# A change to a kernel

A Trainium2 kernel in Tile. Each change is traced through the code before it is run; then its result is given, and at the end why.

## The inputs

From the reference program:

~~~python
kernel_name = 'mk_flamingo_gated_d2_seqx_r4_f7f0a2'
~~~

The reference program's inputs, by name, type and shape:

~~~text
x: float32 [8, 256, 256]
ctx_1024: float32 [8, 120, 256]
mask_Bx1x1xS2_ff0: float32 [8, 1, 1, 120]
g_xattn: float32 [2]
g_ffn: float32 [2]
L0_xattn_Wq: float32 [256, 256]
L0_xattn_bq: float32 [256]
L0_xattn_Wk: float32 [256, 256]
L0_xattn_bk: float32 [256]
L0_xattn_Wv: float32 [256, 256]
L0_xattn_bv: float32 [256]
L0_xattn_Wo: float32 [256, 256]
L0_xattn_bo: float32 [256]
L0_ffn_router_w: float32 [256, 8]
L0_ffn_w_gate: float32 [8, 256, 688]
L0_ffn_w_up: float32 [8, 256, 688]
L0_ffn_w_down: float32 [8, 688, 256]
L1_xattn_Wq: float32 [256, 256]
L1_xattn_bq: float32 [256]
L1_xattn_Wk: float32 [256, 256]
L1_xattn_bk: float32 [256]
L1_xattn_Wv: float32 [256, 256]
L1_xattn_bv: float32 [256]
L1_xattn_Wo: float32 [256, 256]
L1_xattn_bo: float32 [256]
L1_ffn_router_w: float32 [8, 256]
L1_ffn_w1_all: float32 [8, 256, 256]
L1_ffn_w2_all: float32 [8, 256, 256]
~~~

## The kernel

This version passes the check below. Parts that the changes do not touch are left out, as marked.

~~~python
from contextlib import ExitStack
import concourse.bass as bass
import concourse.tile as tile
from concourse import mybir
from concourse.bass import ts
from concourse.masks import make_identity
from concourse._compat import with_exitstack
F32 = mybir.dt.float32
BF16 = mybir.dt.bfloat16
F16 = mybir.dt.float16
F32R = mybir.dt.float32r
I32 = mybir.dt.int32
AF = mybir.ActivationFunctionType
ALU = mybir.AluOpType
AX = mybir.AxisListType
PSUM = bass.MemoryType.PSUM
DRAM = bass.MemoryType.DRAM
PE, SP = mybir.EngineType.PE, mybir.EngineType.SP
P = 128
D = 256
NC = D // P
B, S, SK = 8, 256, 120
H, DH = 16, 16
NT = B * S
NTT = NT // P
TB = S // P
GROUPS = ((0, 1), (2, 3), (4, 5), (6,), (7,))
NG = len(GROUPS)
QH = 4
NHG = H // QH
VW = DH + 1
E = 8
# ... lines 33 to 35 left out
BIG = 3.0e38
ROW = D + 4
SX = SW = 2.0 ** 8
NXA = 7
NQS = 4
QSLOT = (0, 1, 2, 3, 0, 1, 2, 0), (0, 1, 2, 3, 0, 1, 2, 3)
KSLOT = (0, 1, 2, 0), (0, 1, 2, 0)
NVA = 3
NXR = 5
KP = 2 * P
MAGIC = float(0x5F3759DF)
CAP = NT + P
NB = (2 * NT + E * (P - 1)) // P
NL = 2 * NT // P
NPB = E + NB - NL
@with_exitstack
def flamingo_block(ctx, tc, x, ctxT, mask, gates, colb, rowb,
                   wq0, wk0, wv0, wo0, r0, wg0, wu0, wd0,
                   wq1, wk1, wv1, wo1, r1, w11, w21, out):
    nc = tc.nc
    const = ctx.enter_context(tc.tile_pool(name="const", bufs=1))
    dram = ctx.enter_context(tc.tile_pool(name="dram", bufs=1, space=DRAM))
    small = ctx.enter_context(tc.tile_pool(name="small", bufs=2))
    def dtile(shape, dt, name):
        return dram.tile(shape, dt, tag=name, name=name)
    xbuf = [dtile([E * CAP + (NB - NL) * P, ROW], F32, f"xbuf{l}") for l in range(2)]
    ybuf = dtile([2 * NT + NPB * P, D], F32, "ybuf")
    xmid = dtile([NT + P, D], F32, "xmid")
# ... lines 64 to 66 left out
    def tiles_of(buf, b):
        return buf[b * S : (b + 1) * S, :].rearrange("(t p) d -> p t d", p=P)
    colb_sb = const.tile([P, 2, 2, NC], F32, tag="colb", name="colb_sb")
    gates_sb = const.tile([P, 4], F32, tag="gates", name="gates_sb")
    ident = const.tile([P, P], F32, tag="ident", name="ident")
    make_identity(nc, ident)
    identb = const.tile([P, P], BF16, tag="identb", name="identb")
    make_identity(nc, identb)
    ones = const.tile([P, P], BF16, tag="ones", name="ones")
    nc.gpsimd.memset(ones, 1.0)
    tri = const.tile([P, P], BF16, tag="tri", name="tri")
    nc.gpsimd.memset(tri, 1.0)
    nc.gpsimd.affine_select(
        out=tri, in_=tri, pattern=[[1, P]], compare_op=ALU.is_gt,
        fill=0.0, base=0, channel_multiplier=-1,
    )
    def counting(pool, shape, pattern, base, mult, name):
        i = pool.tile(shape, I32, tag=name + "_i", name=name + "_i")
        nc.gpsimd.iota(i, pattern=pattern, base=base, channel_multiplier=mult)
        f = pool.tile(shape, F32, tag=name, name=name)
        nc.vector.tensor_copy(f, i)
        return f
    msum = {}
    for l in range(2):
        for g in range(NG + 1):
            msum[l, g] = const.tile([P, E], BF16, tag=f"msum{l}_{g}", name=f"msum{l}_{g}")
    region = counting(const, [P, E], [[CAP // P, E]], 1, 0, "region")
    for l in range(2):
        nc.vector.tensor_copy(msum[l, 0], region)
    ecol = counting(const, [P, E, E], [[1, E], [0, E]], 0, 0, "ecol")
    jcol = counting(const, [P, E, E], [[0, E], [1, E]], 0, 0, "jcol")
    first = const.tile([P, E, E], F32, tag="first", name="first")
    nc.vector.tensor_tensor(first, jcol, ecol, ALU.is_lt)
    upto = const.tile([P, E, E], F32, tag="upto", name="upto")
# ... lines 101 to 105 left out
    tg = const.tile([P, 4], F32, tag="tg", name="tg")
    bq4 = const.tile([P, 2, NC], F32, tag="bq4", name="bq4")
    def weight(pl, src, name, eng):
        w = pl.tile([P, NC, src.shape[1]], F32, tag=name, name=name)
        eng.dma_start(w, src.rearrange("(c p) n -> p c n", p=P))
        return w
    def moments(xs, tag, eng):
        n = len(xs) * TB
        mv = small.tile([P, n, 2], F32, tag=f"mv{tag[0]}", name=f"mv_{tag}", bufs=2)
        v = small.tile([P, n], F32, tag="lnv", name=f"lnv_{tag}")
        w = small.tile([P, n], F32, tag="lnw", name=f"lnw_{tag}")
        r = small.tile([P, n], F32, tag=f"rstd{tag[0]}", name=f"rstd_{tag}", bufs=2)
        u = small.tile([P, n], F32, tag="nwt", name=f"nwt_{tag}")
        def stats(k):
            def do():
                for i in range(TB):
                    st = small.tile([P, 6], F32, tag="st", name=f"st_{tag}_{k}_{i}")
                    nc.vector.bn_stats(st, xs[k][:, i, :])
                    nc.vector.bn_aggr(mv[:, k * TB + i, :], st)
            return do
        def guess():
            eng.tensor_scalar(v, mv[:, :, 1], 1e-5, None, ALU.add)
            eng.tensor_scalar(w, v, -0.5, None, ALU.mult)
            nc.vector.tensor_scalar(r.bitcast(I32), v.bitcast(I32), -0.5, MAGIC, ALU.mult, ALU.add)
        def newton():
            eng.tensor_tensor(u, w, r, ALU.mult)
            eng.tensor_tensor(u, u, r, ALU.mult)
            if eng is nc.vector:
                eng.scalar_tensor_tensor(r, u, 1.5, r, ALU.add, ALU.mult)
            else:
                eng.tensor_scalar(u, u, 1.5, None, ALU.add)
                eng.tensor_tensor(r, r, u, ALU.mult)
        return mv, r, [stats(k) for k in range(len(xs))], [guess, newton, newton, newton]
    QK = 6 * DH
    def attention(l, prepare, source, spread, groups, spare=([], [])):
        KM = QK + 3 if l == 0 else QK
        KT = KM + 3
        with ExitStack() as st:
            def pool(name, bufs, **kw):
                return st.enter_context(
                    tc.tile_pool(name=f"{name}{l}", bufs=bufs, reuse_waits="tile", **kw)
                )
# ... lines 148 to 154 left out
            def stacks(given, tag, which, cols):
                new = [
                    att.tile([P, H, cols], BF16, tag=f"{tag}{i}", name=f"{tag}{l}_{i}")
                    for i in range(max(which) + 1 - len(given))
                ]
                return [(new + given)[i] for i in which]
# ... lines 161 to 164 left out
            if l == 0:
                for b in range(max(QSLOT[0]) + 1):
                    (nc.gpsimd if b else nc.vector).memset(
                        qst[b][QK:KT].rearrange("p h q -> p (h q)").bitcast(F32), ONES)
            for p in range(max(KSLOT[l]) + 1):
                (nc.gpsimd if p else nc.vector).memset(
                    kst[p][QK:KT].rearrange("p h q -> p (h q)").bitcast(F32), ONES)
            xas, mom, tr, qv, probs_, avs, cxs, mxs, nms = {}, {}, {}, {}, {}, {}, {}, {}, {}
            rt = router(l, rw, act, tp, sps)
            plan = []
            def at(when, what, *args):
                plan.append((when, len(plan), lambda: what(*args)))
            def keys(i, p):
                cT, wk = kvsrc[i][:2]
                qv["k", p] = mm.tile([P, NC, 2 * SK], F32, tag="mm", name=f"kps{i}_{p}")
                for c in range(NC):
                    for kc in range(NC):
                        nc.tensor.matmul(
                            qv["k", p][:, c, :], wk[:, kc, ts(c, P)],
                            cT[:, kc, ts(p, 2 * SK)],
                            start=(kc == 0), stop=(kc == NC - 1),
                        )
            def keys_keep(i, p):
                ps = qv.pop(("k", p))
                kr = act.tile([P, NC, S], F32, tag="qr", name=f"kr{i}_{p}", bufs=NQR)
                k4 = kr.rearrange("p c (b k) -> p c b k", k=P)
                for c in range(NC):
                    nc.gpsimd.memset(k4[:, c, :, SK:], 0.0)
                    nc.scalar.activation(
                        k4[:, c, :, :SK], ps[:, c, :].rearrange("p (b k) -> p b k", k=SK),
                        AF.Identity, bias=colb_sb[:, i, 1, c : c + 1],
                    )
                qv["k", p] = kr, act.tile([P, 3, NC, S], BF16, tag="qp", name=f"kp{i}_{p}", bufs=NQR)
            def keys_put(i, p):
                _, kp = qv.pop(("k", p))
                nc.sync.dma_start(
                    kd[i][:, :, ts(p, KP)].rearrange("j (c p) n -> p (j c) n", p=P),
                    kp.rearrange("p j c q -> p (j c) q"),
                )
            def keys_load(i, p):
                k_ = kst[p]
                for r, j in enumerate((0, 1, 2, 0, 1, 0)):
                    nc.sync.dma_start(
                        k_[ts(r, DH)],
                        kd[i][j].rearrange("(h d) n -> d h n", d=DH)[:, :, ts(p, KP)],
                    )
                if i == 0:
                    nc.sync.dma_start(
                        k_[QK:KM], md[:, None, ts(p, KP)].to_broadcast([3, H, KP])
                    )
            vas = {}
            def values(i, b):
                cT, _, wv, bv = kvsrc[i]
                ps = mm.tile([P, 512], F32, tag="mm", name=f"vps{i}_{b}")
                for kc in range(NC):
                    nc.tensor.matmul(
                        ps[:SK, :D], cT[:, kc, ts(b, SK)], wv[:, kc, :],
                        start=(kc == 0), stop=(kc == NC - 1),
                    )
                va = act.tile([SK, H * VW + DH - 1], F32, tag="va", name=f"va{i}_{b}", bufs=NVA)
                nc.gpsimd.memset(va[:, DH : H * VW : VW], 1.0)
                nc.gpsimd.memset(va[:, H * VW :], 0.0)
                vas[b] = ps, va
            def values_keep(i, b):
                ps, va = vas[b]
                nc.vector.tensor_tensor(
                    va[:, : H * VW].rearrange("p (h d) -> p h d", h=H)[:, :, :DH],
                    ps[:SK, :D].rearrange("p (h d) -> p h d", h=H),
                    kvsrc[i][3][:SK].rearrange("p (h d) -> p h d", h=H),
                    ALU.add,
                )
                vas[b] = va
            def norm_load(b):
                xas[b] = source(b, act)
            def norm_stats(g, k):
                if k == 0:
                    eng = nc.vector if g == 0 else nc.gpsimd
                    mom["g", g] = moments([xas[b] for b in groups[g]], f"a{l}_{g}", eng)
                mom["g", g][2][k]()
            def norm_newton(g, j):
                mv, r, _, todo = mom["g", g]
                todo[j]()
                for k, b in enumerate(groups[g]):
                    mom[b] = mv[:, ts(k, TB)], r[:, ts(k, TB)]
            def norm_apply(b):
                mv, r = mom.pop(b)
                tr[b] = act.tile([P, TB, D], F32, tag="xn", name=f"xn{l}_{b}", bufs=1)
                for i in range(TB):
                    nc.vector.tensor_scalar(
                        tr[b][:, i, :], xas[b][:, i, :], mv[:, i, 0:1], r[:, i : i + 1],
                        ALU.subtract, ALU.mult,
                    )
                nc.gpsimd.tensor_tensor(
                    xas[b], xas[b], bo[:, None, :].to_broadcast([P, TB, D]), ALU.add
                )
            def norm_turn(b):
                xn = tr.pop(b)
                tr[b] = tp.tile([P, NC, S], F32, tag="tp", name=f"lnT{l}_{b}")
                for i in range(TB):
                    for c in range(NC):
                        nc.tensor.transpose(tr[b][:, c, ts(i, P)], xn[:, i, ts(c, P)], ident)
            def norm_keep(b):
                xnT = act.tile([P, NC, S], F32, tag="xnT", name=f"xnT{l}_{b}", bufs=2)
                nc.scalar.copy(xnT, tr.pop(b))
                tr[b] = xnT
            def query(b, c):
                if c == 0:
                    qv[b] = mm.tile([P, NC, S], F32, tag="mm", name=f"qps{l}_{b}")
                for kc in range(NC):
                    nc.tensor.matmul(
                        qv[b][:, c, :], wq[:, kc, ts(c, P)], tr[b][:, kc, :],
                        start=(kc == 0), stop=(kc == NC - 1),
                    )
            def query_keep(b):
                ps = qv.pop(b)
                del tr[b]
                qr = act.tile([P, NC, S], F32, tag="qr", name=f"qr{l}_{b}", bufs=NQR)
                for c in range(NC):
                    nc.scalar.activation(
                        qr[:, c, :], ps[:, c, :], AF.Identity,
                        bias=bq4[:, l, c : c + 1], scale=1.0 / DH ** 0.5,
                    )
                qv[b] = qr, act.tile([P, 3, NC, S], BF16, tag="qp", name=f"qp{l}_{b}", bufs=NQR)
            def split(b, j):
                qr, qp = qv[b]
                nc.scalar.copy(qp[:, j], qr)
                nc.gpsimd.tensor_tensor(qr if j == 0 else qp[:, 2], qr, qp[:, j], ALU.subtract)
            def query_put(b):
                _, qp = qv.pop(b)
                nc.sync.dma_start(
                    qd[b % len(qd)].rearrange("j (c p) q -> p (j c) q", p=P),
                    qp.rearrange("p j c q -> p (j c) q"),
                )
            def query_stack(b):
                d_, s_ = qd[b % len(qd)], qst[b]
                for i, j in enumerate((0, 0, 0, 1, 1, 2)):
                    nc.sync.dma_start(s_[ts(i, DH)], d_[j].rearrange("(h d) q -> d h q", d=DH))
            def maxima(b, j):
                t, hg = j // NHG, j % NHG
                if j == 0:
                    mxs[b] = small.tile([P, TB, H], F32, tag="mx", name=f"mx{l}_{b}")
                ps = sps.tile([P, 512], F32, tag="s", name=f"s{l}_{b}_{t}_{hg}")
# ... lines 307 to 317 left out
            def maxima_split(b):
                mx = mxs.pop(b)
                nm = small.tile([P, TB, 3, H], BF16, tag="nm", name=f"nm{l}_{b}")
                nr = small.tile([P, TB, H], F32, tag="nr", name=f"nr{l}_{b}")
                nc.vector.tensor_scalar(nm[:, :, 0, :], mx, -1.0, None, ALU.mult)
                nc.vector.scalar_tensor_tensor(nr, mx, -1.0, nm[:, :, 0, :], ALU.mult, ALU.subtract)
                nc.vector.tensor_copy(nm[:, :, 1, :], nr)
                nc.vector.tensor_tensor(nm[:, :, 2, :], nr, nm[:, :, 1, :], ALU.subtract)
                nms[b] = nm
            def maxima_turn(b):
                nm = nms.pop(b)
                nms[b] = tp.tile([3 * H, S], BF16, tag="tp", name=f"nmp{l}_{b}")
                for t in range(TB):
                    nc.tensor.transpose(
                        nms[b][:, ts(t, P)], nm[:, t].rearrange("p j h -> p (j h)"), identb
                    )
            def maxima_stack(b):
                nt = act.tile([3 * H, S], BF16, tag="nmT", name=f"nmT{l}_{b}", bufs=2)
                nc.scalar.copy(nt, nms.pop(b))
                for j in range(3):
                    nc.sync.dma_start(qst[b][KM + j : KM + j + 1], nt[ts(j, H)])
            def probs(b, n):
                pT = act.tile([SK, 2, S], F32, tag="pT", name=f"pT{l}_{b}_{n}", bufs=4)
                ps = stp.tile([P, 2, S], F32, tag="st", name=f"st{l}_{b}_{n}")
                for j in range(2):
                    h = 2 * n + j
                    nc.tensor.matmul(
                        ps[:, j, :], kst[b // 2][:KT, h, ts(b % 2, P)],
                        qst[b][:KT, h, :], start=True, stop=True,
                    )
                nc.scalar.activation(pT, ps[:SK], AF.Exp)
                probs_[b, n] = pT
            def weigh(b, hg):
                if hg % 2 == 0:
                    avs[b, hg // 2] = avp.tile([P, 2, S], F32, tag="av", name=f"av{l}_{b}_{hg}")
                av = avs[b, hg // 2]
                for j in range(QH):
                    h = hg * QH + j
                    nc.tensor.matmul(
                        av[ts(j, 32), hg % 2, :], vas[b][:, h * VW : h * VW + 32],
                        probs_[b, h // 2][:, j % 2, :], start=True, stop=True,
                    )
            def weigh_keep(b, n):
                a = act.tile([P, 2, S], F32, tag="avs", name=f"avs{l}_{b}_{n}", bufs=3)
                nc.scalar.copy(a, avs.pop((b, n)))
                avs[b, n] = a
            def back(b):
                cxs[b] = [tp.tile([P, H, 32], F32, tag="tp", name=f"bk{l}_{b}_{t}") for t in range(TB)]
                for t in range(TB):
                    for hg in range(NHG):
                        nc.tensor.transpose(
                            cxs[b][t][:, ts(hg, QH), :].rearrange("p h d -> p (h d)"),
                            avs[b, hg // 2][:, hg % 2, ts(t, P)], ident,
                        )
                for n in range(2):
                    del avs[b, n]
            def divide(b):
                cx = act.tile([P, TB, H, DH], F32, tag="cx", name=f"cx{l}_{b}", bufs=1)
                for t in range(TB):
                    pt = cxs[b][t]
                    rd = small.tile([P, H, 1], F32, tag="rd", name=f"rd{l}_{b}_{t}")
                    nc.vector.reciprocal(rd, pt[:, :, DH : DH + 1])
                    nc.vector.tensor_tensor(
                        cx[:, t], pt[:, :, 0:DH], rd.to_broadcast([P, H, DH]), ALU.mult
                    )
                cxs[b] = cx
            def turn(b):
                cx = cxs[b].rearrange("p t h d -> p t (h d)")
                cxs[b] = tp.tile([P, NC, S], F32, tag="tp", name=f"ct{l}_{b}")
                for t in range(TB):
                    for c in range(NC):
                        nc.tensor.transpose(cxs[b][:, c, ts(t, P)], cx[:, t, ts(c, P)], ident)
            def turn_keep(b):
                cxT = act.tile([P, NC, S], F32, tag="xnT", name=f"cxT{l}_{b}", bufs=2)
                nc.scalar.copy(cxT, cxs[b])
                cxs[b] = cxT
            def project(b, i):
                if i == 0:
                    cxs[b] = cxs[b], mm.tile([P, TB, D], F32, tag="mm", name=f"ops{l}_{b}")
                cxT, ps = cxs[b]
                for kc in range(NC):
                    nc.tensor.matmul(
                        ps[:, i, :], cxT[:, kc, ts(i, P)], wo[:, kc, :],
                        start=(kc == 0), stop=(kc == NC - 1),
                    )
            def update(b, i):
                _, ps = cxs[b]
                nc.vector.scalar_tensor_tensor(
                    xas[b][:, i, :], ps[:, i, :], tg[:, l : l + 1], xas[b][:, i, :],
                    ALU.mult, ALU.add,
                )
                if i == TB - 1:
                    del cxs[b]
                    if l == 0:
                        nc.sync.dma_start(tiles_of(xmid, b), xas[b])
            def plan_keys(i, p, o, gap):
                at(o, keys, i, p)
                at(o + gap, keys_keep, i, p)
                for j in range(2):
                    at(o + (2 + j) * gap, split, ("k", p), j)
                at(o + 4 * gap, keys_put, i, p)
# ... lines 419 to 428 left out
            for b in range(B):
# ... lines 430 to 442 left out
                for j in range(2 * NHG):
                    at(o - 11 + j, maxima, b, j)
                at(o - 3.5, maxima_split, b)
                at(o - 3, maxima_turn, b)
                at(o - 2.6, maxima_stack, b)
                for n in range(H // 2):
                    at(o + n - 0.5, probs, b, n)
                for hg in range(NHG):
                    at(o + 2 * hg + 2.2, weigh, b, hg)
                at(o + 4.7, weigh_keep, b, 0)
                at(o + 8.7, weigh_keep, b, 1)
                at(o + 10, back, b)
                at(o + 11, divide, b)
                at(o + 12, turn, b)
                at(o + 12.5, turn_keep, b)
                for i in range(TB):
                    at(o + 13.2 + 0.4 * i, project, b, i)
                    at(o + 14 + 0.3 * i, update, b, i)
                for when, what, *args in rt.steps(b, xas):
                    at(o + when, what, *args)
            for when, what, *args in spread(act):
                at(when, what, *args)
            for _, _, do in sorted(plan, key=lambda e: e[:2]):
                do()
    scats = {0: [], 1: []}
    def free(later, earlier, why):
        for e in earlier:
            tc.declare_no_dep(later.ins, e.ins, reason=why)
    class router:
        def __init__(self, l, rw, act, tps, pss):
            self.l, self.rw, self.act, self.tps, self.pss = l, rw, act, tps, pss
            self.logits, self.xrs, self.mom, self.ps = {}, {}, {}, {}
        def steps(self, b, xas):
            g = [n for n in range(NG) if b in GROUPS[n]][0]
            yield 15, self.stats, g, GROUPS[g].index(b), xas
            if b != GROUPS[g][-1]:
                return
            for j in range(4):
                yield 15.3 + 0.3 * j, self.newton, g, j
            for k, b in enumerate(GROUPS[g]):
                yield 16.5 + 3 * k, self.apply, b, xas
                yield 17 + 3 * k, self.turn, b
                yield 17.6 + 3 * k, self.keep, b
                yield 18.2 + 3 * k, self.score, b
                yield 19 + 3 * k, self.score_keep, b
            for j, step in enumerate(self.choose(g)):
                yield 19.2 + 3 * k + 0.15 * j, step
        def place(self, b):
            g = [n for n in range(NG) if b in GROUPS[n]][0]
            return g, (b - GROUPS[g][0]) * TB, len(GROUPS[g]) * TB
        def stats(self, g, k, xas):
            if k == 0:
                self.mom[g] = moments([xas.get(b) for b in GROUPS[g]], f"f{self.l}_{g}", nc.vector)
            self.mom[g][2][k]()
        def newton(self, g, j):
            self.mom[g][3][j]()
        def apply(self, b, xas):
# ... lines 500 to 503 left out
            xr = self.xrs[b] = self.act.tile(
                [P, TB, ROW], F32, tag="xr", name=f"xr{l}_{b}", bufs=NXR - l
            )
            for i in range(TB):
# ... lines 508 to 510 left out
                )
            nc.gpsimd.tensor_copy(xr[:, :, D], token[l][:, ts(b, TB)])
        def turn(self, b):
            self.ps[b] = self.tps.tile([P, NC, S], F32, tag="tp", name=f"fT{self.l}_{b}")
            for i in range(TB):
                for c in range(NC):
                    nc.tensor.transpose(
                        self.ps[b][:, c, ts(i, P)], self.xrs[b][:, i, ts(c, P)], ident
                    )
        def keep(self, b):
            xnT = self.act.tile([P, NC, S], F32, tag="xnT", name=f"xfT{self.l}_{b}", bufs=2)
            nc.scalar.copy(xnT, self.ps[b])
            self.ps[b] = xnT
        def score(self, b):
            xnT = self.ps[b]
            ps = self.pss.tile([P, 512], F32, tag="s", name=f"rps{self.l}_{b}")
            for i in range(TB):
                for kc in range(NC):
                    nc.tensor.matmul(
                        ps[:, ts(i, E)], xnT[:, kc, ts(i, P)], self.rw[:, kc, :],
                        start=(kc == 0), stop=(kc == NC - 1),
                    )
            self.ps[b] = ps
        def score_keep(self, b):
            g, i0, n = self.place(b)
            if i0 == 0:
                self.logits[g] = small.tile([P, n, E], F32, tag="v", name=f"v{self.l}_{g}")
            nc.vector.tensor_copy(
                self.logits[g][:, i0 : i0 + TB, :].rearrange("p t e -> p (t e)"),
                self.ps.pop(b)[:, : TB * E],
            )
        def choose(self, g):
            l, tag = self.l, f"{self.l}_{g}"
            T = len(GROUPS[g]) * TB
            dve, pool = nc.vector, nc.gpsimd
            todo, t = [], {}
            def add(f, *a, **kw):
                todo.append(lambda: f(*[x() if callable(x) else x for x in a], **kw))
            def s(name, *shape, dt=F32):
                def make():
                    t[name] = small.tile([P, *shape], dt, tag=f"{name}{T}", name=f"{name}{tag}")
                todo.append(make)
            def wide(name):
                return lambda: t[name].to_broadcast([P, T, E])
            def tl(name):
                return lambda: t[name]
            def begin():
                t["v"] = self.logits.pop(g)
                for n in ("m1", "sm", "e2", "den", "c0"):
                    t[n] = small.tile([P, T, 1], F32, tag=n, name=f"{n}{tag}")
                for n in ("cnt", "ex"):
                    t[n] = small.tile([P, T, E], F32, tag=n, name=f"{n}{tag}")
                for n in ("gt", "eq"):
                    t[n] = small.tile([P, T, E, E], F32, tag=n, name=f"{n}{tag}", bufs=1)
                for n in ("oh", "po"):
                    t[n] = small.tile([P, 2, T, E], F32, tag=n, name=f"{n}{tag}")
                t["sel"] = small.tile([P, T, E], F32, tag="sel", name=f"sel{tag}")
                t["mb"] = small.tile([P, T, E], BF16, tag="mb", name=f"mb{tag}")
                t["used"] = small.tile([P, E], F32, tag="used", name=f"used{tag}")
                t["meta"] = small.tile([P, T, 3], F32, tag="meta", name=f"meta{tag}")
                t["rows"] = small.tile([P, 2, T, 1], I32, tag="rows", name=f"rows{tag}")
            def vj():
                return t["v"][:, :, None, :].to_broadcast([P, T, E, E])
            def ve():
                return t["v"][:, :, :, None].to_broadcast([P, T, E, E])
            def col(c):
                return lambda: t["meta"][:, :, c : c + 1]
            def oh(k):
                return lambda: t["oh"][:, k]
            todo.append(begin)
            add(dve.tensor_tensor, tl("gt"), vj, ve, ALU.subtract)
            add(dve.scalar_tensor_tensor, tl("eq"), tl("gt"), 0.0,
                lambda: first[:, None].to_broadcast([P, T, E, E]), ALU.is_equal, ALU.mult)
            add(dve.tensor_reduce, tl("m1"), tl("v"), AX.X, ALU.max)
            add(dve.tensor_tensor, tl("ex"), tl("v"), wide("m1"), ALU.subtract)
            add(nc.scalar.activation, tl("ex"), tl("ex"), AF.Exp)
            add(dve.scalar_tensor_tensor, tl("gt"), tl("gt"), 0.0, tl("eq"), ALU.is_gt, ALU.add)
            add(dve.tensor_reduce, tl("cnt"), tl("gt"), AX.X, ALU.add)
            add(dve.tensor_scalar, tl("mb"), tl("cnt"), 1.5, None, ALU.is_lt)
            for k in range(2):
                add(dve.tensor_scalar, oh(k), tl("cnt"), float(k), None, ALU.is_equal)
            def position():
                t["pos"] = self.pss.tile([P, T, E], F32, tag="s", name=f"pos{tag}")
                ps = t["pos"]
                nc.tensor.matmul(ps, tri, t["mb"], start=True, stop=False)
                for d in range(1, T):
                    nc.tensor.matmul(ps[:, d:], ones, t["mb"][:, : T - d], start=False, stop=False)
                nc.tensor.matmul(
                    ps, ones, msum[l, g][:, None, :].to_broadcast([P, T, E]), start=False, stop=True
                )
            todo.append(position)
            add(dve.tensor_tensor, tl("sel"), oh(1), tl("ex"), ALU.mult)
            add(dve.tensor_reduce, tl("e2"), tl("sel"), AX.X, ALU.add)
            for k in range(2):
                add(dve.tensor_tensor, lambda k=k: t["po"][:, k], oh(k), tl("pos"), ALU.mult)
            def row_numbers():
                with nc.allow_low_precision(reason="whole numbers"):
                    dve.tensor_reduce(t["rows"], t["po"], AX.X, ALU.add)
            todo.append(row_numbers)
            if l == 0:
                add(dve.tensor_reduce, tl("sm"), tl("ex"), AX.X, ALU.add)
                add(dve.scalar_tensor_tensor, tl("den"), tl("sm"), 1e-6, tl("e2"), ALU.mult, ALU.add)
                add(dve.tensor_scalar, tl("den"), tl("den"), 1.0, None, ALU.add)
            else:
                add(dve.tensor_scalar, tl("den"), tl("e2"), 1.0, None, ALU.add)
            add(dve.reciprocal, tl("den"), tl("den"))
            add(dve.tensor_scalar, tl("c0"), tl("den"), tg[:, 2 + l : 3 + l], None, ALU.mult)
            add(dve.tensor_tensor, col(2), tl("e2"), tl("c0"), ALU.mult)
            add(dve.tensor_tensor, col(1), tl("c0"), col(2), ALU.subtract)
            add(dve.tensor_tensor, tl("sel"), oh(0),
                lambda: ecol[:, :, 0][:, None, :].to_broadcast([P, T, E]), ALU.mult)
            add(dve.tensor_reduce, col(0), tl("sel"), AX.X, ALU.add)
            for n, b in enumerate(GROUPS[g]):
                add(pool.tensor_copy, lambda b=b: self.xrs[b][:, :, D + 1 :],
                    lambda n=n: t["meta"][:, ts(n, TB), :])
            for n, b in enumerate(GROUPS[g]):
                for i in range(TB):
                    for k in range(2):
                        todo.append(lambda b=b, n=n, i=i, k=k: self.scatter(
                            self.xrs[b][:, i, :], t["rows"][:, k, n * TB + i, :]))
            add(dve.tensor_reduce, tl("used"),
                lambda: t["oh"].rearrange("p k t e -> p e k t"), AX.XY, ALU.add)
            add(dve.tensor_tensor, msum[l, g + 1], msum[l, g], tl("used"), ALU.add)
            return todo
        def scatter(self, xr, rows):
            s = nc.gpsimd.indirect_dma_start(
                out=xbuf[self.l], out_offset=bass.IndirectOffsetOnAxis(ap=rows, axis=0),
                in_=xr, in_offset=None,
            )
            free(s, scats[self.l], "the rows that two scatters write are different")
            scats[self.l].append(s)
    def layout(l, sc, pool, ptag):
        def s(shape, name, dt=F32):
            return sc.tile(shape, dt, tag=name, name=f"{name}_{l}")
        v = nc.vector
        ps = pool.tile([P, 512], F32, tag=ptag, name=f"cnt{l}")
        nc.tensor.matmul(ps[:, :E], ones, msum[l, NG], start=True, stop=True)
        off, n = s([P, E], "off"), s([P, E], "n")
        v.tensor_copy(off, ps[:, :E])
# ... lines 650 to 655 left out
        nb = s([P, E], "nb")
        v.tensor_reduce(nb, cmp, AX.X, ALU.add)
        ends = s([P, E, E], "ends")
        v.tensor_tensor(ends, upto, nb[:, None, :].to_broadcast([P, E, E]), ALU.mult)
        end = s([P, E], "end")
        v.tensor_reduce(end, ends, AX.X, ALU.add)
        v.scalar_tensor_tensor(off, end, -float(P), off, ALU.mult, ALU.add)
        step = s([P, E], "step")
        v.tensor_tensor(step[:, : E - 1], off[:, 1:], off[:, : E - 1], ALU.subtract)
        nc.gpsimd.memset(step[:, E - 1 :], 0.0)
        past = s([P, NB, E], "past")
        v.tensor_tensor(
            past, bidx[:, :, None].to_broadcast([P, NB, E]),
            end[:, None, :].to_broadcast([P, NB, E]), ALU.is_ge,
        )
        eb, row, tmp = s([P, NB], "eb"), s([P, NB], "row"), s([P, NB, E], "pastn")
        v.tensor_reduce(eb, past, AX.X, ALU.add)
        v.tensor_tensor(tmp, past, step[:, None, :].to_broadcast([P, NB, E]), ALU.mult)
        v.tensor_reduce(row, tmp, AX.X, ALU.add)
        v.scalar_tensor_tensor(row, bidx, float(P), row, ALU.mult, ALU.add)
        live, idle = s([P, NB], "live"), s([P, NB], "idle")
        v.tensor_scalar(live, eb, float(E), None, ALU.is_lt)
        v.tensor_scalar(idle, bidx, float(P), float(E * CAP - NL * P), ALU.mult, ALU.add)
        v.scalar_tensor_tensor(row, row, off[:, 0:1], idle, ALU.add, ALU.subtract)
        v.tensor_tensor(row, row, live, ALU.mult)
        blk_i = s([P, 2, NB], "blk_i", I32)
        v.tensor_tensor(blk_i[:, 1, :], row, idle, ALU.add)
        v.tensor_scalar(eb, eb, float(E - 1), None, ALU.min)
        v.tensor_copy(blk_i[:, 0, :], eb)
        return blk_i, eb
    PASSES = ((0, 0), (1, 0), (0, 1))
    WHY = "computed on the chip within these bounds"
    class blocks:
        def __init__(self, l, blk, wk, tps, mms):
            self.l, (self.blk_i, self.eb), self.wk, self.tps, self.mms = l, blk, wk, tps, mms
            self.done = []
        def tile(self, shape, tag, b, dt=F32, bufs=2):
            return self.wk.tile(shape, dt, tag=tag, name=f"{tag}{self.l}_{b}", bufs=bufs)
        def fetch(self, b):
            r = nc.values_load(
                self.blk_i[0:1, 1, b : b + 1], engines=[SP], min_val=0,
                max_val=E * CAP + (NB - NL - 1) * P, skip_runtime_bounds_check_because=WHY,
            )
            xg = self.tile([P, ROW], "xg", b, bufs=4)
            nc.sync.dma_start(xg, xbuf[self.l][bass.ds(r, P), :])
            return xg
        def expert(self, b, eng):
            return nc.values_load(
                self.blk_i[0:1, 0, b : b + 1], engines=[eng], min_val=0, max_val=E - 1,
                skip_runtime_bounds_check_because=WHY,
            )
        def turn_x(self, b, xg):
            pt = self.tps.tile([P, 512], F32, tag="xt", name=f"xt{self.l}_{b}")
            for c in range(NC):
                nc.tensor.transpose(pt[:, ts(c, P)], xg[:, ts(c, P)], ident)
            k0 = self.tile([P, 1], "k0", b)
            nc.vector.tensor_tensor(k0, xg[:, D + 1 : D + 2], self.eb[:, b : b + 1], ALU.is_equal)
            dest = self.tile([P, 1], "dest", b, I32, bufs=6)
            if self.l == 0:
                nc.vector.tensor_copy(dest, xg[:, D : D + 1])
            else:
                nc.vector.scalar_tensor_tensor(
                    dest, k0, -float(NT), xg[:, D : D + 1], ALU.mult, ALU.add
                )
            cw = self.tile([P, 1], "cw", b, bufs=6)
            nc.vector.scalar_tensor_tensor(
                cw, k0, xg[:, D + 2 : D + 3], xg[:, D + 3 : D + 4], ALU.mult, ALU.add
            )
            xT = self.tile([P, 2, NC, P], "xgT", b, F16 if self.l == 0 else F32R)
            hi, lo = (xT[:, i].rearrange("p c q -> p (c q)") for i in range(2))
            if self.l == 0:
                nc.scalar.activation(hi, pt[:, :D], AF.Copy, scale=SX)
                nc.vector.scalar_tensor_tensor(lo, pt[:, :D], SX, hi, ALU.mult, ALU.subtract)
            else:
                nc.scalar.copy(hi, pt[:, :D])
                nc.vector.tensor_tensor(lo, pt[:, :D], hi.bitcast(F32), ALU.subtract)
            return xT, (dest, cw)
        def turn_h(self, b, h):
            ff = h.shape[1]
            nf = -(-ff // P)
            pt = self.tps.tile([P, 2, 512], F32, tag="ht", name=f"ht{self.l}_{b}", bufs=1)
            pf = pt.rearrange("p a b -> p (a b)")
            for f in range(nf):
                n = min(P, ff - f * P)
                nc.tensor.transpose(pf[:n, ts(f, P)], h[:, f * P : f * P + n], ident)
            hT = self.tile([P, 2, nf * P], "hT", b, F32R)
# ... lines 742 to 748 left out
        def down(self, b, hT, ff, wd, dest):
            nf = -(-ff // P)
            ps = self.mms.tile([P, 512], F32, tag="y", name=f"y{self.l}_{b}")
            for f in range(nf):
                n = min(P, ff - f * P)
                for i, (p, q) in enumerate(PASSES):
                    nc.tensor.matmul(
# ... lines 756 to 758 left out
            yt = self.tile([P, D], "yt", b, bufs=3)
            dest, cw = dest
            nc.scalar.activation(yt, ps[:, :D], AF.Copy, scale=cw)
            if self.l == 0:
                nc.gpsimd.indirect_dma_start(
                    out=xmid, out_offset=bass.IndirectOffsetOnAxis(ap=dest, axis=0),
                    in_=yt, in_offset=None, compute_op=ALU.add,
                )
                return
            s = nc.gpsimd.indirect_dma_start(
                out=ybuf, out_offset=bass.IndirectOffsetOnAxis(ap=dest, axis=0),
                in_=yt, in_offset=None,
            )
            free(s, self.done, "the rows that two scatters write are different")
            self.done.append(s)
    def experts0(wi, between):
        with ExitStack() as st:
            def pool(name, bufs, **kw):
                return st.enter_context(tc.tile_pool(name=name, bufs=bufs, reuse_waits="tile", **kw))
            wk = pool("m0", 1)
            big3 = pool("m0big", 1, space=PSUM)
            tps = pool("m0tps", 2, space=PSUM)
            mms = pool("m0mms", 1, space=PSUM)
            blk_i = layout(0, wk, mms, "y")
            bl = blocks(0, blk_i, wk, tps, mms)
            nfull, rest = FF0 // P, FF0 % P
            def fetch_down(b):
                e = bl.expert(b, SP)
                raw = bl.tile([P, NF0, D], "wdr", b)
                nc.sync.dma_start(
                    raw[:, :nfull, :],
                    wd0[bass.ds(e, 1), : nfull * P, :].rearrange("e (c p) d -> p (e c) d", p=P),
                )
                nc.sync.dma_start(
                    raw[:rest, nfull, :], wd0[bass.ds(e, 1), nfull * P :, :].rearrange("e p d -> (e p) d")
                )
                return raw
            def split_down(b, raw):
                wd = bl.tile([P, 2, NF0, D], "wd", b, F32R)
                for n, a, z in ((P, 0, nfull), (rest, nfull, NF0)):
                    nc.scalar.copy(wd[:n, 0, a:z], raw[:n, a:z])
                    nc.gpsimd.tensor_tensor(
                        wd[:n, 1, a:z], raw[:n, a:z], wd[:n, 0, a:z].bitcast(F32), ALU.subtract
                    )
                return wd
            def hidden(b, xT, e):
                ps = big3.tile([P, 3, 512], F32, tag="h", name=f"h0_{b}")
                for n0 in range(0, 2 * FF0, 512):
                    m = min(512, 2 * FF0 - n0)
                    for kc in range(NC):
                        for i, (p, q) in enumerate(PASSES):
                            nc.tensor.matmul(
                                ps[:, n0 // 512, :m], xT[:, p, kc, :],
                                wi[:, bass.ds(e, 1), q, kc, n0 : n0 + m].rearrange("p e n -> p (e n)"),
                                start=(kc == 0 and i == 0), stop=(kc == NC - 1 and i == 2),
                            )
                pf = ps.rearrange("p a b -> p (a b)")
                sg = bl.tile([P, FF0], "sg", b)
                h = bl.tile([P, FF0], "hh", b)
                nc.scalar.activation(sg, pf[:, :FF0], AF.Silu, scale=1.0 / (SX * SW))
                nc.vector.scalar_tensor_tensor(
                    h, pf[:, FF0 : 2 * FF0], 1.0 / (SX * SW), sg, ALU.mult, ALU.mult
                )
                return h
            xgs, xTs, hs, hTs, dst, raws, wds = {}, {}, {}, {}, {}, {}, {}
            AHEAD = 3
            for b in range(AHEAD):
                xgs[b] = bl.fetch(b)
            for b in range(NB + 2):
                if b == 3:
                    between(wk)
                if b + AHEAD < NB:
                    xgs[b + AHEAD] = bl.fetch(b + AHEAD)
                if b < NB:
                    raws[b] = fetch_down(b)
                if b == 0:
                    xTs[0], dst[0] = bl.turn_x(0, xgs.pop(0))
                if b < NB:
                    hs[b] = hidden(b, xTs.pop(b), bl.expert(b, PE))
                if b + 1 < NB:
                    xTs[b + 1], dst[b + 1] = bl.turn_x(b + 1, xgs.pop(b + 1))
                if 0 <= b - 1 < NB:
                    wds[b - 1] = split_down(b - 1, raws.pop(b - 1))
                    hTs[b - 1] = bl.turn_h(b - 1, hs.pop(b - 1))
                if 0 <= b - 2 < NB:
                    wd = wds.pop(b - 2)
                    bl.down(b - 2, hTs.pop(b - 2), FF0, lambda n, q, f: wd[:n, q, f, :], dst.pop(b - 2))
    def experts1(weights):
        w1, w2 = weights
        with ExitStack() as st:
            def pool(name, bufs, **kw):
                return st.enter_context(tc.tile_pool(name=name, bufs=bufs, reuse_waits="tile", **kw))
            wk = pool("m1", 1)
            big3 = pool("m1big", 2, space=PSUM)
            tps = pool("m1tps", 2, space=PSUM)
            mms = pool("m1mms", 1, space=PSUM)
            blk_i = layout(1, wk, mms, "y")
            bl = blocks(1, blk_i, wk, tps, mms)
            def hidden(b, xT, e):
                ps = big3.tile([P, FF1], F32, tag="h", name=f"h1_{b}")
                for kc in range(NC):
                    for i, (p, q) in enumerate(PASSES):
                        nc.tensor.matmul(
                            ps, xT[:, p, kc, :],
                            w1[:, bass.ds(e, 1), q, kc, :].rearrange("p e n -> p (e n)"),
                            start=(kc == 0 and i == 0), stop=(kc == NC - 1 and i == 2),
                        )
                rl = bl.tile([P, FF1], "sg", b)
                h = bl.tile([P, FF1], "hh", b)
# ... lines 868 to 871 left out
            AHEAD = 3
            for b in range(AHEAD):
                xgs[b] = bl.fetch(b)
            for b in range(NB + 2):
                if b + AHEAD < NB:
                    xgs[b + AHEAD] = bl.fetch(b + AHEAD)
                if b == 0:
                    xTs[0], dst[0] = bl.turn_x(0, xgs.pop(0))
                if b < NB:
                    es[b] = bl.expert(b, PE)
                    hs[b] = hidden(b, xTs.pop(b), es[b])
                if b + 1 < NB:
                    xTs[b + 1], dst[b + 1] = bl.turn_x(b + 1, xgs.pop(b + 1))
                if 0 <= b - 1 < NB:
                    hTs[b - 1] = bl.turn_h(b - 1, hs.pop(b - 1))
                if 0 <= b - 2 < NB:
                    e = es.pop(b - 2)
                    bl.down(
                        b - 2, hTs.pop(b - 2), FF1,
                        lambda n, q, f: w2[:n, bass.ds(e, 1), q, f, :].rearrange("p e n -> p (e n)"),
                        dst.pop(b - 2),
                    )
    NQR = 1
    kvsrc = {}
    def kv_source(i, cT, wk, wv, bv):
        kvsrc[i] = cT, wk, wv, bv
        c4 = ctxT.rearrange("(c p) n -> p c n", p=P)
        nc.sync.dma_start(wk, (wk0, wk1)[i].rearrange("(c p) n -> p c n", p=P))
        nc.sync.dma_start(cT[:, :, ts(0, 2 * SK)], c4[:, :, ts(0, 2 * SK)])
        yield
        nc.sync.dma_start(wv, (wv0, wv1)[i].rearrange("(c p) n -> p c n", p=P))
        nc.sync.dma_start(bv, rowb[2 * i * D : (2 * i + 1) * D].partition_broadcast(P))
        nc.sync.dma_start(cT[:, :, 2 * SK :], c4[:, :, 2 * SK :])
    def load_params(l, pers):
        wq_, wo_, r_ = ((wq0, wo0, r0), (wq1, wo1, r1))[l]
        wq = weight(pers, wq_, f"wq{l}", nc.sync)
        wo = weight(pers, wo_, f"wo{l}", nc.sync)
        rw = weight(pers, r_, f"rw{l}", nc.sync)
        bo = pers.tile([P, D], F32, tag=f"bo{l}", name=f"bo{l}")
        nc.sync.dma_start(bo, rowb[(2 * l + 1) * D : (2 * l + 2) * D].partition_broadcast(P))
        return wq, wo, rw, bo
    params = {}
    ONES = 1.00193786621
    def padding(l, pl):
        pad = pl([P, ROW])
        nc.gpsimd.memset(pad, 0.0)
        nc.gpsimd.memset(pad[:, D + 1 : D + 2], -1.0)
        nc.gpsimd.tensor_copy(pad[:, D : D + 1], padids[l][:, 0:1])
        for rows, k0, k1 in (
            (xbuf[l][: E * CAP].rearrange("(e r) d -> r e d", e=E)[:P], 0, E),
            (xbuf[l][E * CAP :].rearrange("(e r) d -> r e d", r=P), E, NPB),
        ):
            nc.sync.dma_start(rows, pad[:, None, :].to_broadcast([P, k1 - k0, ROW]))
            if l == 1:
                nc.sync.dma_start(rows[:, :, D : D + 1], padids[l][:, k0:k1, None])
    with tc.tile_pool(name="w0", bufs=1) as w0:
        wi = w0.tile([P, E, 2, NC, 2 * FF0], F16, tag="wi", name="wi")
        used = {}
        def carve(e, shape, dt=F32):
            n = 1
            for k in shape[1:]:
                n *= k
            n = n * (2 if dt is BF16 else 4) // 2
            o = used.get(e, 0)
            used[e] = o + n
            v = wi[: shape[0], e].rearrange("p i c n -> p (i c n)")
            assert used[e] <= v.shape[1]
            v = v[:, o : o + n].bitcast(dt)
            return v.rearrange("p (a b) -> p a b", a=shape[1]) if len(shape) == 3 else v
# ... lines 941 to 961 left out
        def source0(b, act):
            xa = act.tile([P, TB, D], F32, tag="xa", name=f"xa0_{b}", bufs=NXA)
            nc.scalar.dma_start(xa, tiles_of(x, b))
            return xa
        items = [(e, m, kc) for e in range(E) for m in range(2) for kc in range(NC)]
        def spread0(pl):
            raws = {}
            def load(e, m, kc):
                raws[e, m, kc] = pl.tile([P, FF0], F32, tag="raw", name=f"raw{e}_{m}_{kc}", bufs=3)
                nc.sync.dma_start(raws[e, m, kc], (wg0, wu0)[m][e, ts(kc, P), :])
            def split(e, m, kc, q):
                hi, lo = (wi[:, e, i, kc, m * FF0 : (m + 1) * FF0] for i in range(2))
                raw = raws[e, m, kc]
                if q == 0:
                    nc.scalar.activation(hi, raw, AF.Copy, scale=SW)
                else:
                    nc.vector.scalar_tensor_tensor(lo, raw, SW, hi, ALU.mult, ALU.subtract)
# ... lines 979 to 985 left out
            def pads():
                w = kvsrc[0][1].rearrange("p c n -> p (c n)")
                padding(0, lambda shape: w[:, :ROW])
                nc.gpsimd.memset(w[:, ROW : ROW + P], 0.0)
                for half in ts(0, P), ts(1, P):
                    nc.sync.dma_start(xmid[NT:, half], w[:, ROW : ROW + P])
            yield 32.0, pads
        attention(0, prepare0, source0, spread0, ((0,), (1, 2), (3, 4), (5, 6), (7,)), spare)
        pers1 = ctx.enter_context(
            tc.tile_pool(name="pers1", bufs=1, side="right", reuse_waits="tile")
        )
        src1 = kv_source(
            1, *(pers1.tile([P, NC, n], F32, tag=t, name=f"{t}1_")
                 for t, n in (("cT", B * SK), ("wk", D), ("wv", D))),
            pers1.tile([P, D], F32, tag="bv", name="bv1_"),
        )
        def between(pl):
            params[1] = load_params(1, pers1)
            for _ in src1:
                pass
            nc.vector.tensor_scalar(params[1][3], params[1][3], tg[:, 1:2], None, ALU.mult)
            padding(1, lambda shape: pl.tile(shape, F32, tag="pad", name="pad1"))
        experts0(wi, between)
    keep = ctx.enter_context(tc.tile_pool(name="keep", bufs=1, reuse_waits="tile"))
    xks = {}
    with tc.tile_pool(name="w1", bufs=1, reuse_waits="tile") as pw1:
        w1 = pw1.tile([P, E, 2, NC, FF1], F32R, tag="w1", name="w1")
        w2 = pw1.tile([P, E, 2, NF1, D], F32R, tag="w2", name="w2")
        def source1(b, act):
            xks[b] = keep.tile([P, TB, D], F32, tag=f"xk{b}", name=f"xk{b}")
            nc.sync.dma_start(xks[b], tiles_of(xmid, b))
            return xks[b]
        def spread1(pl):
            raws = {}
            def load(e, m):
                raws[e, m] = pl.tile([P, 2, D], F32, tag="raw1", name=f"raw1_{e}_{m}", bufs=2)
                nc.sync.dma_start(raws[e, m], (w11, w21)[m][e].rearrange("(c p) n -> p c n", p=P))
            def split(e, m, q):
                w = (w1, w2)[m]
                if q == 0:
                    nc.scalar.copy(w[:, e, 0], raws[e, m])
                else:
                    nc.gpsimd.tensor_tensor(
                        w[:, e, 1], raws[e, m], w[:, e, 0].bitcast(F32), ALU.subtract
                    )
# ... lines 1031 to 1038 left out
    with tc.tile_pool(name="cmb", bufs=1, reuse_waits="tile") as cmb:
        for b in range(B):
            for k in range(2):
                yk = cmb.tile([P, TB, D], F32, tag=f"yk{k}", name=f"yk{b}_{k}", bufs=4)
# ... lines 1043 to 1045 left out
def kernel(**inputs):
# ... lines 1047 to 1050 left out
    def cols(v):
        return v.reshape(NC, P).T
# ... lines 1053 to 1074 left out
    aps = {
        k[3:]: nc.dram_tensor(k, v.shape, mybir.dt.from_np(v.dtype), kind="ExternalInput").ap()
        for k, v in arrays.items()
    }
    out = nc.dram_tensor("out", (NT, D), F32, kind="ExternalOutput").ap()
# ... lines 1080 to 1084 left out
~~~

## The check

Each version is built for the chip and then run in the instruction-level simulator with its race detector on. The run must end, and the outputs must be finite and agree with the reference within bounds. A version can fail by a data race, a semaphore race, a deadlock, NaN or inf, wrong values, a read of memory that it has not written, or a refusal by the build. The simulator fills memory that was never written with NaN and refuses most reads of bytes that still belong to an earlier tile. Tile gives a tile its slot at its first write; tiles of one tag take their slots in the order in which the code first writes them, while other ready work may be reordered; a deadlock over slots is found when the kernel is built.

## Change 1, to the kernel above

~~~diff
--- before.py
+++ after.py
@@ -42,6 +42,7 @@
 KSLOT = (0, 1, 2, 0), (0, 1, 2, 0)
 NVA = 3
 NXR = 5
+WARP = 0.6, 0.4, 9.0
 KP = 2 * P
 MAGIC = float(0x5F3759DF)
 CAP = NT + P
@@ -174,6 +175,9 @@
             plan = []
             def at(when, what, *args):
                 plan.append((when, len(plan), lambda: what(*args)))
+            def late(b, when):
+                w = {B - 2: WARP[0], B - 1: WARP[1]}.get(b, 1.0)
+                return 8 * b + (when if when < WARP[2] else WARP[2] + (when - WARP[2]) * w)
             def keys(i, p):
                 cT, wk = kvsrc[i][:2]
                 qv["k", p] = mm.tile([P, NC, 2 * SK], F32, tag="mm", name=f"kps{i}_{p}")
@@ -449,17 +453,17 @@
                     at(o + n - 0.5, probs, b, n)
                 for hg in range(NHG):
                     at(o + 2 * hg + 2.2, weigh, b, hg)
-                at(o + 4.7, weigh_keep, b, 0)
-                at(o + 8.7, weigh_keep, b, 1)
-                at(o + 10, back, b)
-                at(o + 11, divide, b)
-                at(o + 12, turn, b)
-                at(o + 12.5, turn_keep, b)
+                at(late(b, 4.7), weigh_keep, b, 0)
+                at(late(b, 8.7), weigh_keep, b, 1)
+                at(late(b, 10), back, b)
+                at(late(b, 11), divide, b)
+                at(late(b, 12), turn, b)
+                at(late(b, 12.5), turn_keep, b)
                 for i in range(TB):
-                    at(o + 13.2 + 0.4 * i, project, b, i)
-                    at(o + 14 + 0.3 * i, update, b, i)
+                    at(late(b, 13.2 + 0.4 * i), project, b, i)
+                    at(late(b, 14 + 0.3 * i), update, b, i)
                 for when, what, *args in rt.steps(b, xas):
-                    at(o + when, what, *args)
+                    at(late(b, when), what, *args)
             for when, what, *args in spread(act):
                 at(when, what, *args)
             for _, _, do in sorted(plan, key=lambda e: e[:2]):
@@ -662,7 +666,7 @@
         v.scalar_tensor_tensor(off, end, -float(P), off, ALU.mult, ALU.add)
         step = s([P, E], "step")
         v.tensor_tensor(step[:, : E - 1], off[:, 1:], off[:, : E - 1], ALU.subtract)
-        nc.gpsimd.memset(step[:, E - 1 :], 0.0)
+        v.memset(step[:, E - 1 :], 0.0)
         past = s([P, NB, E], "past")
         v.tensor_tensor(
             past, bidx[:, :, None].to_broadcast([P, NB, E]),
@@ -697,7 +701,7 @@
                 max_val=E * CAP + (NB - NL - 1) * P, skip_runtime_bounds_check_because=WHY,
             )
             xg = self.tile([P, ROW], "xg", b, bufs=4)
-            nc.sync.dma_start(xg, xbuf[self.l][bass.ds(r, P), :])
+            self.fetched = nc.sync.dma_start(xg, xbuf[self.l][bass.ds(r, P), :])
             return xg
         def expert(self, b, eng):
             return nc.values_load(
@@ -709,7 +713,7 @@
             for c in range(NC):
                 nc.tensor.transpose(pt[:, ts(c, P)], xg[:, ts(c, P)], ident)
             k0 = self.tile([P, 1], "k0", b)
-            nc.vector.tensor_tensor(k0, xg[:, D + 1 : D + 2], self.eb[:, b : b + 1], ALU.is_equal)
+            self.turned = nc.vector.tensor_tensor(k0, xg[:, D + 1 : D + 2], self.eb[:, b : b + 1], ALU.is_equal)
             dest = self.tile([P, 1], "dest", b, I32, bufs=6)
             if self.l == 0:
                 nc.vector.tensor_copy(dest, xg[:, D : D + 1])
@@ -825,8 +829,9 @@
             for b in range(AHEAD):
                 xgs[b] = bl.fetch(b)
             for b in range(NB + 2):
-                if b == 3:
-                    between(wk)
+                if b == 4:
+                    with tc.issue_after(bl.fetched.ins), tc.issue_after(bl.turned.ins):
+                        between(wk)
                 if b + AHEAD < NB:
                     xgs[b + AHEAD] = bl.fetch(b + AHEAD)
                 if b < NB:
~~~

### Trace

1. The diff, hunk by hunk.
 - `WARP = 0.6, 0.4, 9.0` is a new constant.
 - `late(b, when)` is a new time map inside `attention`. It is the identity up to 9.0. Above that it scales by 0.6 for b=6, 0.4 for b=7 and 1.0 otherwise.
 - Weigh_keep, back, divide, turn, turn_keep, project, update and all `rt.steps` take their plan times from `late`. This touches the trace order of tags "tp", "mm", "cx", "xnT", "s", of the router's `small` tags, and of the const tiles `msum[l, g]`.
 - In `layout`, the memset of `step[:, E - 1 :]` moves from Pool to DVE.
 - `fetch` and `turn_x` keep handles, `self.fetched` and `self.turned`.
 - `between(wk)` moves from trip 3 to trip 4, under two `tc.issue_after` blocks.

2. The memset. `v` is `nc.vector`, and `step` is an SBUF F32 tile [P, E]. The operand is column 7 only, and the preceding subtract writes columns 0 to 6. Both writers are now on DVE, and the reader `tmp` follows in the code. Legal and complete.

3. The handles and `between`. At trip 4, before `bl.fetch(7)`, the last fetch is that of trip 3 with `b + AHEAD` = 6. The last `turn_x` is `turn_x(4)`, also from trip 3. Both handles therefore exist, and `.ins` is the attribute `free` already uses on such results. The block adds NoSync edges from later instructions on SP and on DVE to earlier ones, so no edge points backwards. NB = (4096 + 1016) // 128 = 39, so trip 4 is reached. `params[1]` and the xbuf[1] padding are still written in `experts0`, ahead of layer 1's attention. Can the move leave a read of `params[1]` unserved? Its readers outside `between` come after `experts0(wi, between)` in the code, and the one inside follows `load_params`, so it cannot.

4. Order within one batch. Both weights are positive, so `late` is increasing for each b. The latest calls left on `o` that feed wrapped ones, directly or through another call, are `probs` (last at o+6.5) and `weigh` (last at o+8.2). The wrapped `weigh_keep` at 8.7 is below 9 and unmoved, and `back` for b=7 lands at 56+9+0.4 = 65.4, after 64.7. The definition of `o` is left out, but the comparisons below use only wrapped calls. Within a batch, producers still precede consumers.

5. Order between batches. The router carries a running count from group to group. `position` reads `msum[l, g][:, None, :]`, and the last step of `choose(g)` is `add(dve.tensor_tensor, msum[l, g + 1], msum[l, g], tl("used"), ALU.add)`. GROUPS is (0,1), (2,3), (4,5), (6,), (7,). Question: is group 2's write of `msum[0, 3]` still traced before group 3's read of it, now that b=6 is compressed and b=5 is not?

6. Counting the steps of `choose` for l=0. begin 0, gt 1, eq 2, m1 3, ex 4, Exp 5, gt 6, cnt 7, mb 8, oh 9 and 10, position 11, sel 12, e2 13, po 14 and 15, row_numbers 16, sm 17, den 18 and 19, reciprocal 20, c0 21, col(2) 22, col(1) 23, sel 24, col(0) 25. A group of two then has copies 26 and 27, scatters 28 to 35, used 36, msum 37. A group of one has copy 26, scatters 27 to 30, used 31, msum 32.

7. First trip, groups 0 and 1, unwarped. Group 0 ends with b=1 and k=1, so step j is at 8+22.2+0.15j, and its msum write is at 35.75. Group 1's `position` is at 24+22.2+1.65 = 47.85. The order holds.

8. Groups 2 and 3. Group 2 yields its choice at outer b=5, weight 1.0, so step j is at 40+22.2+0.15j. Its msum write (j=37) is at 67.75. Group 3 yields at b=6 with k=0, so `position` has when = 19.2+1.65 = 20.85. Before the change that was 48+20.85 = 68.85, later than 67.75 by 1.1. Now it is 48+9+11.85·0.6 = 64.11, earlier by 3.64. `sorted(plan, key=lambda e: e[:2])` runs the callbacks by time, so group 3's matmul on `msum[0, 3]` is traced before anything has written that tile.

9. Does another line write `msum[0, 3]` earlier? The tiles are created for g in `range(NG + 1)`, but the printed initialisation is only `nc.vector.tensor_copy(msum[l, 0], region)`. Lines 101 to 105, left out, lie just after `upto`; nothing printed points to an msum write there, and the passing order needs none. Group 3's own last step, at 57+15·0.6 = 66.0, also reads `msum[0, 3]` before 67.75, and it writes `msum[0, 4]` from it. The scheduler tracks dependencies in traced order, so the later write becomes a write after these reads and cannot serve them.

10. Groups 3 and 4. Group 4's `position` is at 65+11.85·0.4 = 69.74, after the `msum[0, 4]` write at 66.0. That pair keeps its order, though its value derives from the unwritten tile. Layer 1 repeats the fault: group 2's msum write is j=35 at 67.45, and group 3's position is again at 64.11.

11. Slot tags now interleaved. `gt` has bufs=1. Group 3's first write is at 57+10.35·0.6 = 63.21, and group 2's last read (cnt, j=7) is at 63.25. Is that a deadlock? The cnt of group 2 does not depend on group 3, and ready work may pass the blocked write, so the slot can still be released. For `eq`, group 2's last read at 63.1 precedes group 3's write at 63.3. The buffer counts of the PSUM pools are left out, so those tags cannot be counted here.

12. Weighing. The certain fault is the read of `msum[0, 3]` ahead of its only visible writer: group 3's positions and row numbers would be built from bytes no one has written. It is fixed by trace order, so it occurs on every schedule, and in layer 0 first. The forecast is a read of never-written memory. Less likely forms of the same fault are a builder refusal, a deadlock over a tile with no slot, or NaN noticed downstream.

Verdict before the run: it reads memory that it has not written, or goes out of bounds (chance of passing: 4 in 100).

### Result

The version read memory that it had not written, or went out of bounds.

~~~text
RuntimeError: Attempt to read data for sbuf tensor msum0_3_94 (id: 15) accessed memory that's uninitialized
~~~

## Trying a fix

Step 8 found this fault: `msum0_3` in the message is `msum[0, 3]`, read by group 3's `position` at 64.11, before group 2's write at 67.75. A third weight, 0.7 for b=5, brings that write to 62.125 (61.915 in layer 1) and keeps both existing weights.

~~~diff
--- before.py
+++ after.py
@@ -43,5 +43,5 @@
 NVA = 3
 NXR = 5
-WARP = 0.6, 0.4, 9.0
+WARP = 0.6, 0.4, 9.0, 0.7
 KP = 2 * P
 MAGIC = float(0x5F3759DF)
@@ -177,5 +177,5 @@
                 plan.append((when, len(plan), lambda: what(*args)))
             def late(b, when):
-                w = {B - 2: WARP[0], B - 1: WARP[1]}.get(b, 1.0)
+                w = {B - 3: WARP[3], B - 2: WARP[0], B - 1: WARP[1]}.get(b, 1.0)
                 return 8 * b + (when if when < WARP[2] else WARP[2] + (when - WARP[2]) * w)
             def keys(i, p):
~~~

Group 2 now finishes `choose` at 62.125, before group 3 begins at 63.12. Group 2 itself begins at 58.24, after group 1's write at 51.75, so every count is written before it is read, and `gt` no longer interleaves. The transpose of b=5 ends at 57.12, before `back` of b=6 at 57.6. Left-out buffer counts and the first run of `issue_after` in `experts0` remain the risks, and they look smaller than the gain. Chance of passing: 80 in 100.

The patched version passed the check.

The run confirms that the weight 0.7 for b=5 lets the whole check pass; it was not run on a chip. The patch cures the fault: group 3's read is now traced after group 2's write and so depends on it, and only the plan times of b=5 past 9.0 change. The moved memset and the `issue_after` blocks passed with it, untested alone. The forecast's weighing of left-out buffer counts was a guess. No other group's hand-over needs mending.

## Why change 1 failed

Dependencies follow traced order, so a later write cannot serve an earlier read. `sorted(plan, key=lambda e: e[:2])` fixes that order. Before the change equal weights kept a margin of 1.1 between the two steps. A chip would run the same order (not run): arbitrary bytes would enter the row numbers that steer the scatters.

The trace in hindsight. Step 8 decided it; its times recount correctly, as do the step indices of step 6 and the layer 1 figure 67.45 in step 10. Step 9 rested partly on left-out lines after `upto`; the message settles that none of them fills the whole of `msum[0, 3]` before the read. Step 11's deadlock question is closed too: the failing version was built and reached the simulator. The PSUM tag counts that step left open stopped neither that build nor the patched version, which ran to its end.

To carry over. When batches' plan times are scaled unequally, recompute the time of every step that hands a running value from one group to the next, and check that each write is still traced before the next group's read.
